# Reworked hand-over from the first graph layer to the attention layer: memory layout of the attention pools, per-engine ordering edges, and split mask and feature loads

A Trainium2 kernel in Tile, reviewed for correctness before it was run.

## The reference

~~~python
import numpy as np
import jax
import jax.numpy as jnp
def _softmax(x, axis=-1):
    return jax.nn.softmax(x, axis=axis)
def _gelu(x):
    return jax.nn.gelu(x, approximate=True)
def _silu(x):
    return jax.nn.silu(x)
def _sigmoid(x):
    return jax.nn.sigmoid(x)
def _layernorm(x, axis=-1, eps=1e-5):
    m = jnp.mean(x, axis=axis, keepdims=True)
    v = jnp.var(x, axis=axis, keepdims=True)
    return (x - m) / jnp.sqrt(v + eps)
def _scatter_add(tgt, idx, src, axis=0):
    return tgt.at[idx].add(src)
def _segment_sum(src, seg, n):
    return jax.ops.segment_sum(src, seg, n)
kernel_name = 'mk_adj_preln_d2_adj_1024_ccf1ec'
def setup_inputs(seed: int = 0):
    np.random.seed(seed)
    _w = jnp.asarray
    def _rec_inputs():
        import jax
        import jax.numpy as jnp
        _gk = jax.random.key(seed)
        x = 0.5 + 0.2887 * jax.random.normal(jax.random.fold_in(_gk, 1), (3327, 1024), jnp.float32)
        _a = jax.random.bernoulli(jax.random.fold_in(_gk, 2), 0.00480914, (3327, 3327))
        _a = jnp.logical_or(_a, jnp.swapaxes(_a, -1, -2))
        _a = jnp.logical_or(_a, jnp.eye(3327, dtype=bool))
        _af = _a.astype(jnp.float32)
        _af = _af * jax.random.uniform(jax.random.fold_in(_gk, 3), (3327, 3327), jnp.float32, 0.05, 1)
        adj = _af
        return x, adj
    x, adj = _rec_inputs()
    def _L0_gnn_setup():
        import jax, jax.numpy as jnp
        import numpy as np
        NBITS = 4
        N_NODES = 8192
        IN_F = 1024
        OUT_F = 1024
        def _act_quant(x, alpha, b):
            n = float(2 ** b - 1)
            xd = x / alpha
            xc = jnp.minimum(xd, 1.0)
            xq = jnp.round(xc * n) / n
            return xq * alpha
        def _weight_quant(w, alpha, b):
            n = float(2 ** b - 1)
            wd = w / alpha
            wc = jnp.clip(wd, -1.0, 1.0)
            wq = jnp.round(jnp.abs(wc) * n) / n * jnp.sign(wc)
            return wq * alpha
        key = jax.random.key(seed)
        k1, k2, k3 = jax.random.split(key, 3)
        stdv = 1.0 / np.sqrt(OUT_F)
        inp = {'input': jax.random.uniform(k1, (N_NODES, IN_F), dtype=jnp.float32), 'adj': jax.random.uniform(k2, (N_NODES, N_NODES), dtype=jnp.float32), 'adj_scaling_factor': jnp.float32(2.0), 'weight': jax.random.uniform(k3, (IN_F, OUT_F), minval=-stdv, maxval=stdv, dtype=jnp.float32), 'wgt_alpha': jnp.float32(3.0), 'act_alpha': jnp.float32(1.0), 'act_alpha2': jnp.float32(1.0)}
        return inp
    _L0_gnn_all = _L0_gnn_setup()
    _L0_gnn_in = {k: v for k, v in _L0_gnn_all.items() if k in ('adj_scaling_factor', 'weight', 'wgt_alpha', 'act_alpha', 'act_alpha2', )}
    del _L0_gnn_all
    def _L1_gnn_setup():
        import jax, jax.numpy as jnp
        import numpy as np
        ALPHA = 0.2
        NEG = -9000000000000000.0
        N, NFEAT, NHID, NHEADS = (4096, 1024, 64, 8)
        EMB = NHID * NHEADS
        key = jax.random.key(seed)
        ks = jax.random.split(key, 16)
        x = jax.random.normal(ks[0], (N, NFEAT), dtype=jnp.float32)
        adj = (jax.random.uniform(ks[1], (N, N)) < 0.01).astype(jnp.float32)
        adj = jnp.maximum(adj, jnp.eye(N, dtype=jnp.float32))
        s = 0.05
        W = jax.random.normal(ks[2], (NHEADS, NFEAT, NHID), dtype=jnp.float32) * s
        a1 = jax.random.normal(ks[3], (NHEADS, NHID), dtype=jnp.float32) * s
        a2 = jax.random.normal(ks[4], (NHEADS, NHID), dtype=jnp.float32) * s
        W1 = jax.random.normal(ks[5], (EMB // 2, EMB), dtype=jnp.float32) * s
        b1 = jnp.zeros((EMB // 2,), dtype=jnp.float32)
        W2 = jax.random.normal(ks[6], (NFEAT // 4, EMB // 2), dtype=jnp.float32) * s
        b2 = jnp.zeros((NFEAT // 4,), dtype=jnp.float32)
        W3 = jax.random.normal(ks[7], (NFEAT // 2, NFEAT // 4), dtype=jnp.float32) * s
        b3 = jnp.zeros((NFEAT // 2,), dtype=jnp.float32)
        W4 = jax.random.normal(ks[8], (NFEAT, NFEAT // 2), dtype=jnp.float32) * s
        b4 = jnp.zeros((NFEAT,), dtype=jnp.float32)
        return {'x': x, 'adj': adj, 'W': W, 'a1': a1, 'a2': a2, 'W1': W1, 'b1': b1, 'W2': W2, 'b2': b2, 'W3': W3, 'b3': b3, 'W4': W4, 'b4': b4}
    _L1_gnn_all = _L1_gnn_setup()
    _L1_gnn_in = {k: v for k, v in _L1_gnn_all.items() if k in ('W', 'a1', 'a2', 'W1', 'b1', 'W2', 'b2', 'W3', 'b3', 'W4', 'b4', )}
    del _L1_gnn_all
    return {
        "x": x,
        "adj": adj,
        "L0_gnn_adj_scaling_factor": _L0_gnn_in["adj_scaling_factor"],
        "L0_gnn_weight": _L0_gnn_in["weight"],
        "L0_gnn_wgt_alpha": _L0_gnn_in["wgt_alpha"],
        "L0_gnn_act_alpha": _L0_gnn_in["act_alpha"],
        "L0_gnn_act_alpha2": _L0_gnn_in["act_alpha2"],
        "L1_gnn_W": _L1_gnn_in["W"],
        "L1_gnn_a1": _L1_gnn_in["a1"],
        "L1_gnn_a2": _L1_gnn_in["a2"],
        "L1_gnn_W1": _L1_gnn_in["W1"],
        "L1_gnn_b1": _L1_gnn_in["b1"],
        "L1_gnn_W2": _L1_gnn_in["W2"],
        "L1_gnn_b2": _L1_gnn_in["b2"],
        "L1_gnn_W3": _L1_gnn_in["W3"],
        "L1_gnn_b3": _L1_gnn_in["b3"],
        "L1_gnn_W4": _L1_gnn_in["W4"],
        "L1_gnn_b4": _L1_gnn_in["b4"],
    }
def reference(x, adj, L0_gnn_adj_scaling_factor, L0_gnn_weight, L0_gnn_wgt_alpha, L0_gnn_act_alpha, L0_gnn_act_alpha2, L1_gnn_W, L1_gnn_a1, L1_gnn_a2, L1_gnn_W1, L1_gnn_b1, L1_gnn_W2, L1_gnn_b2, L1_gnn_W3, L1_gnn_b3, L1_gnn_W4, L1_gnn_b4):
    import jax
    import jax.numpy as jnp
    def _L0_gnn_ref(input, adj, adj_scaling_factor, weight, wgt_alpha, act_alpha, act_alpha2):
        import jax, jax.numpy as jnp
        import numpy as np
        NBITS = 4
        N_NODES = 8192
        IN_F = 1024
        OUT_F = 1024
        def _act_quant(x, alpha, b):
            n = float(2 ** b - 1)
            xd = x / alpha
            xc = jnp.minimum(xd, 1.0)
            xq = jnp.round(xc * n) / n
            return xq * alpha
        def _weight_quant(w, alpha, b):
            n = float(2 ** b - 1)
            wd = w / alpha
            wc = jnp.clip(wd, -1.0, 1.0)
            wq = jnp.round(jnp.abs(wc) * n) / n * jnp.sign(wc)
            return wq * alpha
        bit = NBITS
        wb = bit - 1
        mean = jax.lax.stop_gradient(jnp.mean(weight))
        std = jax.lax.stop_gradient(jnp.std(weight, ddof=1))
        w_norm = (weight - mean) / std
        weight_q = _weight_quant(w_norm, wgt_alpha, wb)
        x = _act_quant(input, act_alpha, bit)
        wgt_delta = wgt_alpha / (2 ** (bit - 1) - 1)
        act_delta = act_alpha / (2 ** bit - 1)
        support = jnp.matmul(x / act_delta, weight_q / wgt_delta)
        support = support * act_delta * wgt_delta
        support = jax.nn.relu(support)
        support_q = _act_quant(support, act_alpha2, bit)
        support_delta = act_alpha2 / (2 ** bit - 1)
        output = jnp.matmul(adj / adj_scaling_factor, support_q / support_delta)
        return output * adj_scaling_factor * support_delta
    def _L1_gnn_ref(x, adj, W, a1, a2, W1, b1, W2, b2, W3, b3, W4, b4):
        import jax, jax.numpy as jnp
        import numpy as np
        ALPHA = 0.2
        NEG = -9000000000000000.0
        N, NFEAT, NHID, NHEADS = (4096, 1024, 64, 8)
        EMB = NHID * NHEADS
        Wh = jnp.einsum('nf,hfd->hnd', x, W)
        e_src = jnp.einsum('hnd,hd->hn', Wh, a1)
        e_dst = jnp.einsum('hnd,hd->hn', Wh, a2)
        e = jax.nn.leaky_relu(e_src[:, :, None] + e_dst[:, None, :], ALPHA)
        e = jnp.where(adj[None] > 0, e, NEG)
        att = jax.nn.softmax(e, axis=-1)
        h = jnp.einsum('hnm,hmd->hnd', att, Wh)
        h = jax.nn.elu(h)
        enc = jnp.transpose(h, (1, 0, 2)).reshape(x.shape[0], -1)
        out = jax.nn.relu(enc @ W1.T + b1)
        out = jax.nn.relu(out @ W2.T + b2)
        out = jax.nn.relu(out @ W3.T + b3)
        out = out @ W4.T + b4
        return out
    h = jnp.maximum(_layernorm(x, axis=-1), 0.0)
    x = x + _L0_gnn_ref(h, adj, L0_gnn_adj_scaling_factor, L0_gnn_weight, L0_gnn_wgt_alpha, L0_gnn_act_alpha, L0_gnn_act_alpha2)
    h = jnp.maximum(_layernorm(x, axis=-1), 0.0)
    x = x + _L1_gnn_ref(h, adj, L1_gnn_W, L1_gnn_a1, L1_gnn_a2, L1_gnn_W1, L1_gnn_b1, L1_gnn_W2, L1_gnn_b2, L1_gnn_W3, L1_gnn_b3, L1_gnn_W4, L1_gnn_b4)
    return x
~~~

## The kernel before

This version passed the check below.

Parts that the change does not touch are left out, as marked.

~~~python
from contextlib import ExitStack, nullcontext
import concourse.bass as bass
import concourse.tile as tile
from concourse import mybir
from concourse._compat import with_exitstack
from concourse.masks import make_identity
F32 = mybir.dt.float32
BF16 = mybir.dt.bfloat16
F32R = mybir.dt.float32r
U8 = mybir.dt.uint8
U16 = mybir.dt.uint16
U32 = mybir.dt.uint32
F8 = mybir.dt.float8e4
I8 = mybir.dt.int8
AF = mybir.ActivationFunctionType
ALU = mybir.AluOpType
AX = mybir.AxisListType
PSUM = bass.MemoryType.PSUM
DRAM = bass.MemoryType.DRAM
P = 128
N = 3327
T = (N + P - 1) // P
NP = T * P
TH = T // 2
F = 1024
KF = F // P
FC = F // 512
NH = 8
HD = 64
EMB = NH * HD
HC = HD + 1
FW = 6 * HC
EDGE = 64
BIG = 2.0**60
D1, D2, D3 = 256, 256, 512
EPS = 1e-5
SLOPE = 0.2
ROUND = 12582912.0
QA = 15.0
QW = 7.0
SUBS = [range(0, 7), range(7, 13), range(13, 20), range(20, 26)]
PARTS = SUBS
GROUPS = [(0, 1), (2, 3), (4, 5), (6,), (7, 8), (9, 10), (11, 12)]
BATCHES = {12: 0, T - 3: 13}
GT = 2
WORDS = T * 4 * HC
def rows_of(t):
    return min(P, N - t * P)
def row_pieces(t):
    n = rows_of(t)
    m = n - n % 16
    return [r for r in (slice(0, m), slice(m, n)) if r.stop > r.start]
@with_exitstack
def two_layer_kernel(
# ... lines 55 to 76 left out
):
    nc = tc.nc
    const = ctx.enter_context(tc.tile_pool(name="const", bufs=1))
    dram = ctx.enter_context(tc.tile_pool(name="dram", bufs=1, space=DRAM))
    small = ctx.enter_context(tc.tile_pool(name="small", bufs=4))
    ident = const.tile([P, P], F32, name="ident")
    make_identity(nc, ident)
    ident_b = const.tile([P, P], BF16, name="ident_b")
    nc.vector.tensor_copy(ident_b, ident)
    x1_d = dram.tile([NP, F], F32, name="x1_d")
    mask_d = dram.tile([T, P, T, P], U8, name="mask_d")
    feat_d = dram.tile([T, NH, P, FW], BF16, name="feat_d")
    src_d = [dram.tile([NH, len(sub) * P], F32, name=f"src_d{i}") for i, sub in enumerate(SUBS)]
    enc_d = dram.tile([2, NP, EMB], U16, name="enc_d")
    const.tile([P, 160], F32, name="gap")
    ndst = const.tile([P, T, NH], F32, name="ndst")
    large_dst = const.tile([P, T, NH], F32, name="large_dst")
    srcs = const.tile([P, T, NH], F32, name="srcs")
    ratio = const.tile([P, T, NH], F32, name="ratio")
    def reciprocal(t, name):
        r = const.tile([P, 1], F32, name=name)
        tc.keep_in_program_order(nc.vector.reciprocal(r, t))
        return r
    def scaled(t, c, name):
        r = const.tile([P, 1], F32, name=name)
        nc.gpsimd.tensor_scalar(r, t, c, None, ALU.mult)
        return r
    def load_rows(dst, ap, t):
        if rows_of(t) < P:
            nc.gpsimd.memset(dst, 0.0)
        for r in row_pieces(t):
            nc.sync.dma_start(dst[r], ap[t * P + r.start : t * P + r.stop, :])
    def half_inverse(v, tag, pin=lambda ins: ins):
        s, r, q = (small.tile([P, 1], F32, tag=tag + c, name=tag + c) for c in "srq")
# ... lines 111 to 113 left out
        pin(nc.vector.reciprocal(r, q))
        return r
    def normalised(dst, src):
        stats = small.tile([P, FC, 6], F32, tag="stats", name="stats")
        for c in range(FC):
            nc.vector.bn_stats(stats[:, c, :], src[:, c * 512 : (c + 1) * 512])
        mv = small.tile([P, 2], F32, tag="mv", name="mv")
        nc.vector.bn_aggr(mv, stats.rearrange("p c s -> p (c s)"))
        ins = nc.vector.tensor_scalar(dst, src, mv[:, 0:1], 0.0, ALU.subtract, ALU.max)
        v = small.tile([P, 1], F32, tag="lnv", name="lnv")
        nc.vector.tensor_scalar(v, mv[:, 1:2], EPS, None, ALU.add)
        return ins, v
    def queue_behind(ins, other):
        tc.add_manual_dep(
            ins.ins,
            other.ins.name,
            mybir.DependencyInfo(mybir.DependencyClass.NoSync, mybir.DependencyReason.DATA),
            reason="queue_behind",
        )
    def halves_of_words(words):
        return words.bitcast(U16).rearrange("p (n two) -> p two n", two=2)
    def large(stack, name, shape, dtype=F32):
        pool = tc.tile_pool(name=name, bufs=1, side="right", reuse_waits="tile")
        return stack.enter_context(pool).tile(shape, dtype, name=name)
    with tc.tile_pool(name="at", bufs=2, reuse_waits="tile") as atp:
        turned = None
        def adjacency(t, js, mk, turned):
            nj = len(js)
            r = slice(js[0], js[0] + nj)
            at = atp.tile([P, 7, P], F32, tag="at", name="at", bufs=3)[:, :nj]
            if mk is None:
                mk = atp.tile([P, T, P], U8, tag="mk", name="mk")
            with tc.issue_after(turned.ins) if js is PARTS[0] and turned is not None else nullcontext():
                ins = nc.sync.dma_start(at, adj_t[t][:, r, :])
            if t == 0:
                tc.keep_in_program_order(ins)
            hi = atp.tile([P, 7, P], F32R, tag="hi", name="hi")[:, :nj]
            ins = nc.scalar.copy(hi, at)
            if t == 0:
                tc.keep_in_program_order(ins)
            lo = atp.tile([P, 7, P], F32R, tag="lo", name="lo")[:, :nj]
            nc.vector.tensor_tensor(lo, at, hi.bitcast(F32), ALU.subtract)
            ins = nc.vector.tensor_scalar(mk[:, r], at, 0.0, float(EDGE), ALU.is_gt, ALU.mult)
            if t == 0:
                tc.keep_in_program_order(ins)
            if js is PARTS[-1]:
                if t == T - 1:
                    nc.vector.memset(mk[:, :, rows_of(t) :], EDGE)
                nc.gpsimd.dma_start(mask_d[t], mk)
            return hi, lo, mk
        def adjacencies():
            for t in range(T):
                mk = None
                for js in PARTS:
                    hi, lo, mk = adjacency(t, js, mk, turned)
                    yield hi, lo
        columns = adjacencies()
        w_life = ExitStack()
        w = large(w_life, "w", [P, KF, F])
        with tc.tile_pool(name="s1", bufs=2, reuse_waits="tile") as s1, tc.tile_pool(
            name="s1_mm", bufs=3, space=PSUM, reuse_waits="tile"
        ) as mm_ps, tc.tile_pool(name="s1_tp", bufs=2, space=PSUM, reuse_waits="tile") as tp_ps:
            ones = s1.tile([P, P], F32, name="ones", bufs=1)
            nc.gpsimd.memset(ones, 1.0)
            nth = s1.tile([P, P], F32, name="nth", bufs=1)
            nc.gpsimd.memset(nth, 1.0 / P)
            w_int = s1.tile([P, KF, F], BF16, name="w_int", bufs=1)
            w_stats = s1.tile([P, 2 + 4 * (KF - 2), 3], F32, name="w_stats", bufs=1)
            def pin(ins):
                tc.keep_in_program_order(ins)
            def small_ps(name):
                return mm_ps.tile([P, F], F32, tag="mm", name=name)
            row = const.tile([1, 4], F32, name="row")
# ... lines 187 to 189 left out
            def load(t0):
                xs = s1.tile([P, GT, F], F32, name="xs", bufs=3)
                for q in range(GT):
                    rows[t0 + q] = xs[:, q]
                return lambda q: load_rows(xs[:, q], x, t0 + q)
            def load_pair(t0):
                part = load(t0)
# ... lines 197 to 199 left out
            def half_stats(t, c):
                if c == 0:
                    stats[t] = s1.tile([P, FC, 6], F32, name="stats1", bufs=4)
                pin(nc.vector.bn_stats(stats[t][:, c, :], rows[t][:, c * 512 : (c + 1) * 512]))
            def aggregate(t):
                if t // GT not in mvs:
                    mvs[t // GT] = s1.tile([P, GT, 2], F32, name="mv", bufs=3)
# ... lines 207 to 212 left out
            def measure_on_scalar(mean, squares, src, name):
                junk = s1.tile([P, F], BF16, tag="xq", name="junk", bufs=3)
                total, nmean = (s1.tile([P, 1], F32, name=name + c, bufs=1) for c in "tm")
                pin(nc.scalar.activation(junk, src, AF.Copy, accum_out=total))
                pin(nc.scalar.activation(nmean, total, AF.Copy, scale=-1.0 / F))
                pin(nc.scalar.activation(mean, total, AF.Copy, scale=1.0 / F))
                yield
                junk = s1.tile([P, F], BF16, tag="xq", name="junk", bufs=3)
                pin(nc.scalar.activation(junk, src, AF.Square, bias=nmean, accum_out=squares))
                yield
            def normaliser(p, engine=nc.gpsimd):
                v, s, r, q, nb = (
                    small.tile([P, GT], F32, tag=f"l0{c}", name=f"l0{c}") for c in "vsrqb"
                )
                mv = mvs.pop(p)
                def own(ins):
                    if engine is nc.vector:
                        pin(ins)
# ... lines 231 to 247 left out
            def to_bytes(t):
                rs, nb = ready.pop(t)
                xbs[t] = s1.tile([P, F], U8, name="xb")
# ... lines 251 to 253 left out
            def quantise(t, engine=nc.vector):
                xq = xqs[t] = s1.tile([P, F], BF16, name="xq", bufs=3)
                pin(engine.tensor_scalar(xq, xbs.pop(t), QA, None, ALU.min))
                xqts[t] = s1.tile([P, KF, P], BF16, name="xqt", bufs=4)
                if not by_tensor(t):
                    nc.sync.dma_start_transpose(xqts[t], xqs.pop(t))
            def transpose(t):
                tps[t] = tp_ps.tile([P, KF, P], BF16, name="tp")
# ... lines 262 to 266 left out
            def product(t, c, k):
                if c == 0 and k == 0:
                    mms[t] = mm_ps.tile([P, F], F32, tag="mm", name="mm")
# ... lines 270 to 281 left out
            def support_bytes(t):
                sbs[t] = s1.tile([P, F], U8, tag="sb", name="sb", bufs=3)
                pin(nc.scalar.activation(sbs[t], mms.pop(t), AF.Relu, scale=to_s))
            def support(t, engine=nc.vector):
                pin(engine.tensor_scalar(s_int[t], sbs.pop(t), QA, None, ALU.min))
            loads = [load(t) for t in (0, 2, 4)]
# ... lines 288 to 294 left out
            BY_ACT = (0, 3)
# ... lines 296 to 306 left out
            def scale_and_bias(r, mean, factor, tag):
                b = small.tile([P, 1], F32, name=tag + "b", bufs=1)
# ... lines 309 to 313 left out
            every = const.tile([P, 4], F32, name="every")
# ... lines 315 to 319 left out
            to_q = const.tile([P, 1], F32, name="to_q")
# ... lines 321 to 336 left out
            to_s = const.tile([P, 1], F32, name="to_s")
# ... lines 338 to 345 left out
            w_mv = small.tile([P, 2], F32, name="w_mv")
# ... lines 347 to 350 left out
            dev = small.tile([P, 1], F32, name="w_dev")
# ... lines 352 to 355 left out
            mean = small.tile([P, 1], F32, name="w_mean")
            pin(nc.vector.tensor_copy(mean, ps[:, 0:1]))
            half_stats(1, 1)
            mvs[0] = s1.tile([P, GT, 2], F32, name="mv", bufs=3)
            aggregate(1)
            unbiased = F * F / (F * F - 1.0)
            sw, rw, qw, var = (small.tile([P, 1], F32, name=f"w{c}", bufs=1) for c in "srqv")
            pin(nc.scalar.activation(sw, ps2[:, 0:1], AF.Sqrt, scale=unbiased))
            pin(nc.vector.tensor_scalar(var, ps2[:, 0:1], unbiased, None, ALU.mult))
            v1, s1_, r1, q1 = (small.tile([P, 1], F32, name=f"x1{c}", bufs=1) for c in "vsrq")
# ... lines 366 to 373 left out
            def round_weight(c, k, engine=nc.scalar):
                r = slice(c * 512, (c + 1) * 512)
                wb = wbs[c, k] = s1.tile([P, 512], I8, name="wb", bufs=8)
                if engine is nc.vector:
                    pin(nc.vector.tensor_scalar(wb, w[:, k, r], mean, w_rs, ALU.subtract, ALU.mult))
                else:
                    pin(nc.scalar.activation(wb, w[:, k, r], AF.Identity, bias=w_nb, scale=w_rs))
            def clamp_weight(c, k, engine=nc.gpsimd):
                r = slice(c * 512, (c + 1) * 512)
                pin(engine.tensor_scalar(w_int[:, k, r], wbs.pop((c, k)), QW, -QW, ALU.min, ALU.max))
            def first(i):
                if i == 0:
                    pin(nc.vector.reciprocal(r1, s1_))
# ... lines 387 to 401 left out
            ORDER = """
# ... lines 403 to 432 left out
            V = nc.vector
# ... lines 434 to 490 left out
        with tc.tile_pool(name="wh", bufs=1, reuse_waits="tile") as whp, tc.tile_pool(
            name="s2", bufs=2, reuse_waits="tile"
        ) as s2, tc.tile_pool(name="mm", bufs=2, space=PSUM, reuse_waits="tile") as mm_ps, tc.tile_pool(
            name="s2_wh", bufs=2, space=PSUM, reuse_waits="tile"
        ) as wh_ps, tc.tile_pool(name="s2_sp", bufs=1, space=PSUM, reuse_waits="tile") as sp_ps, tc.tile_pool(
            name="s2_last", bufs=1, space=PSUM, reuse_waits="tile"
        ) as last_ps:
            whead = whp.tile([P, KF, EMB], F32, name="whead")
            a1_t = whp.tile([P, EMB], F32, name="a1_t")
            a2_t = whp.tile([P, EMB], F32, name="a2_t")
            def transposed_by_dma(y):
                ht = s2.tile([P, KF, P], F32, name="ht", bufs=1)
                parts = []
                for c in range(FC):
                    yh = s2.tile([P, 2, 512], U16, name="yh", bufs=2)
                    nc.scalar.copy(yh, halves_of_words(y[:, c * 512 : (c + 1) * 512]))
                    yht = s2.tile([P, KF, P], U16, name="yht", bufs=2)
# ... lines 508 to 517 left out
            def transposed_by_tensor(y):
                ht = s2.tile([P, KF, P], F32, name="ht", bufs=1)
                ends, copies = [], []
                for g in range(KF // 4):
                    tp = last_ps.tile([P, 4, P], F32, tag="last", name="tp2")
# ... lines 523 to 529 left out
            def heads(t, ht, r, own=None):
                if t == T - 1:
                    whm = last_ps.tile([P, EMB], F32, tag="last", name="whm")
                else:
                    whm = wh_ps.tile([P, EMB], F32, name="whm")
# ... lines 535 to 542 left out
                wht = s2.tile([P, EMB], F32, name="wht", bufs=1)
                ins = taken = nc.scalar.activation(wht, whm, AF.Copy, scale=r)
                if t < T - 2:
                    tc.keep_in_program_order(ins)
                src = srcs[:, t]
                dst = small.tile([P, NH], F32, name="dst")
                for a_t, e in ((a1_t, src), (a2_t, dst)):
                    prod = s2.tile([P, EMB], F32, name="prod", bufs=1)
                    products.append(nc.vector.tensor_tensor(prod, wht, a_t, ALU.mult))
                    nc.vector.tensor_reduce(
                        e, prod.rearrange("p (h d) -> p h d", d=HD), AX.X, ALU.add
                    )
                nc.vector.tensor_scalar(ndst[:, t], dst, -1.0, None, ALU.mult)
                nc.vector.tensor_scalar(large_dst[:, t], dst, BIG, None, ALU.mult)
                powers = [nc.scalar.activation(ratio[:, t], src, AF.Exp, scale=1.0 - SLOPE)]
                if t in BATCHES:
                    sp = sp_ps.tile([P, EMB], F32, name="sp")
                    first = BATCHES[t]
                    n = (t + 1 - first) * NH
                    nc.tensor.transpose(
                        sp[:n, :P], srcs[:, first : t + 1].rearrange("p t h -> p (t h)"), ident
                    )
                    srct = s2.tile([P, P], F32, name="srct")
                    nc.scalar.copy(srct[:n], sp[:n, :P])
                    for u in range(first, t + 1):
                        d, sub = next((d, sub) for d, sub in zip(src_d, SUBS) if u in sub)
                        nc.gpsimd.dma_start(
                            d[:, (u - sub[0]) * P : (u - sub[0] + 1) * P],
                            srct[(u - first) * NH : (u - first + 1) * NH],
                        )
                ft = s2.tile([P, NH, 2, HC], F32, name="ft", bufs=1)
                wh3 = wht.rearrange("p (h d) -> p h d", d=HD)
                for q, slope in enumerate((1.0, SLOPE)):
                    powers.append(nc.scalar.activation(ft[:, :, q, HD], dst, AF.Exp, scale=slope))
                    scaled = nc.vector.tensor_tensor(
                        ft[:, :, q, :HD], wh3, ft[:, :, q, HD:].to_broadcast([P, NH, HD]), ALU.mult
                    )
                fw = s2.tile([P, NH, 2, 3, HC], BF16, name="fw", bufs=1)
# ... lines 581 to 583 left out
                lows = nc.vector.tensor_tensor(fw[:, :, :, 2], ft, fw[:, :, :, 1], ALU.subtract)
                if own is not None:
                    nc.scalar.copy(own[:, t], fw[:, 0].rearrange("p q s c -> p (q s c)"))
                nc.gpsimd.dma_start(
                    feat_d[t].rearrange("h p c -> p h c"), fw.rearrange("p h q s c -> p h (q s c)")
                )
                return of_k, products, lows, powers, highs, taken
            before = None
            for t in range(T):
                xt = s2.tile([P, F], F32, name="xt2")
                with tc.issue_after(turned.ins) if turned is not None else nullcontext():
                    load_rows(xt, x, t)
                mm = mm_ps.tile([P, F], F32, tag="mm", name="mm2")
                for js in PARTS:
                    hi, lo = part
                    part = next(columns, None)
                    if js is PARTS[-1] and before is not None and t < T - 1:
                        heads(*before)
                    for q, j in enumerate(js):
                        for which in (hi, lo):
                            for c in range(FC):
                                nc.tensor.matmul(
                                    mm[:, c * 512 : (c + 1) * 512],
                                    which[:, q, :],
                                    s_int[j][:, c * 512 : (c + 1) * 512],
                                    start=(j == 0 and which is hi),
                                    stop=(j == T - 1 and which is lo),
                                )
                if t == 0:
                    for dst, ap in (
                        (whead, w_heads.rearrange("(k p) e -> p k e", p=P)),
                        (a1_t, a1.partition_broadcast(P)),
                        (a2_t, a2.partition_broadcast(P)),
                    ):
                        tc.keep_in_program_order(nc.sync.dma_start(dst, ap))
                y = s2.tile([P, F], F32, name="y", bufs=1)
                nc.scalar.activation(y, mm, AF.Copy, scale=r_asf)
                resumed = nc.vector.tensor_scalar(y, y, asf_t, sup_delta, ALU.mult, ALU.mult)
                nc.vector.tensor_tensor(xt, xt, y, ALU.add)
                nc.gpsimd.dma_start(x1_d[t * P : (t + 1) * P, :], xt)
                _, v = normalised(y, xt)
                r = half_inverse(v, "ln")
                lacking = nc.vector.tensor_scalar(r, r, 2.0, None, ALU.mult)
                if t == T - 1:
                    break
                ht, turned = transposed_by_dma(y)
                before = t, ht, r
            supp.close()
            wide = ctx.enter_context(ExitStack())
            masks = [None] * 3 + [large(wide, "mask3", [P, len(SUBS[3]), T, P], U8)]
            early = ExitStack()
            for si in (2, 1):
                masks[si] = large(early, f"mask{si}", [P, len(SUBS[si]), T, P], U8)
            f_even = large(early, "f_even", [P, T, FW], BF16)
            masks[0] = large(early, "mask0", [P, len(SUBS[0]), T, P], U8)
            of_k, *_ = heads(*before, own=f_even)
            ht, turns, copies = transposed_by_tensor(y)
            queue_behind(turns[0][0], of_k[-1])
            last = heads(T - 1, ht, r, own=f_even)
    attends = [(h, si) for h in range(NH) for si in range(len(SUBS))]
    steps = [(i, g) for i in range(len(attends)) for g in range(len(GROUPS))]
    AHEAD = 2
    BY_VECTOR = (6,)
    with tc.tile_pool(name="srow0", bufs=1, reuse_waits="tile") as srow0, tc.tile_pool(
        name="over", bufs=3, reuse_waits="tile"
    ) as overp, tc.tile_pool(name="sel", bufs=6, reuse_waits="tile") as selp, tc.tile_pool(
        name="srow1", bufs=1, reuse_waits="tile"
    ) as srow1, tc.tile_pool(name="f1", bufs=1, reuse_waits="tile") as f1p, tc.tile_pool(
        name="s3", bufs=1, reuse_waits="tile"
    ) as s3, tc.tile_pool(
        name="s3_acc", bufs=7, space=PSUM, reuse_waits="tile"
    ) as acc_ps, tc.tile_pool(name="s3_m", bufs=1, space=PSUM, reuse_waits="tile") as m_ps:
        f_odd = f1p.tile([P, T, FW], BF16, name="f_odd")
        def pin(ins):
            tc.keep_in_program_order(ins)
            return ins
        def load_features(h, js):
            r = slice(js[0], js[-1] + 1)
            nc.sync.dma_start((f_odd if h % 2 else f_even)[:, r], feat_d[r, h].rearrange("t p c -> p t c"))
        def load_mask(si):
            for b, t in enumerate(SUBS[si]):
                ins = nc.sync.dma_start(masks[si][:, b], mask_d[t])
            return ins
        srows = {}
        def load_src(i):
            h, si = attends[i]
            nb = len(SUBS[si])
            srows[i] = (srow1 if i % 2 else srow0).tile([P, 7, P], F32, tag="srow", name="srow")[:, :nb]
            return nc.sync.dma_start(
                srows[i].rearrange("p b i -> p (b i)"), src_d[si][h].partition_broadcast(P)
            )
        def last_src():
            first = max(BATCHES) + 1
            n = (T - first) * NH
            sp = m_ps.tile([P, 512], F32, tag="mps", name="sp2")
            nc.tensor.transpose(sp[:n, :P], srcs[:, first:].rearrange("p t h -> p (t h)"), ident)
            srct = s3.tile([P, P], F32, name="srct2")
            nc.scalar.copy(srct[:n], sp[:n, :P])
            for u in range(first, T):
                at = u - SUBS[-1][0]
                nc.gpsimd.dma_start(
                    src_d[-1][:, at * P : (at + 1) * P], srct[(u - first) * NH : (u - first + 1) * NH]
                )
        chosen = {}
        def select(n):
            i, g = steps[n]
            h, si = attends[i]
            nb = len(SUBS[si])
            mask = masks[si].bitcast(U32)
            for pair in GROUPS[g]:
                over = overp.tile([P, 7, 2, P], U8, tag="over", name="over")[:, :nb]
                for q in range(2):
                    j = 2 * pair + q
                    if pair in BY_VECTOR:
                        pin(
                            nc.vector.tensor_scalar(
                                over[:, :, q], srows[i], ndst[:, j, h : h + 1], 255.0, ALU.is_gt, ALU.mult
                            )
                        )
                    else:
                        pin(
                            nc.scalar.activation(
                                over[:, :, q], srows[i], AF.Relu, bias=large_dst[:, j, h : h + 1], scale=BIG
                            )
                        )
                sel = selp.tile([P, 2, 7, 2, P], U8, tag="sel", name="sel")
                up, dn = (sel[:, q, :nb].bitcast(U32) for q in range(2))
                of_pair = mask[:, :, 2 * pair : 2 * pair + 2]
                pin(nc.vector.tensor_tensor(up, over.bitcast(U32), of_pair, ALU.bitwise_and))
                pin(nc.vector.tensor_tensor(dn, up, of_pair, ALU.bitwise_xor))
                chosen[i, pair] = sel.bitcast(F8)
        accs = {}
        def sums(n):
            i, g = steps[n]
            h, si = attends[i]
            f = f_odd if h % 2 else f_even
            for b in range(len(SUBS[si])):
                if g == 0:
                    accs[i, b] = acc_ps.tile([P, FW], F32, tag="acc", name="acc")
                for pair in GROUPS[g]:
                    for q in range(2):
                        j = 2 * pair + q
                        for s in range(2):
                            r = slice(s * FW // 2, (s + 1) * FW // 2)
                            pin(
                                nc.tensor.matmul(
                                    accs[i, b][:, r],
                                    chosen[i, pair][:, s, b, q],
                                    f[:, j, r],
                                    start=(j == 0 and s == 0),
                                    stop=(j == T - 1 and s == 1),
                                )
                            )
        def closing(i):
            h, si = attends[i]
            sub = SUBS[si]
            nb = len(sub)
            su = s3.tile([P, 7, 2, HC], F32, tag="su", name="su", bufs=2)
            up, dn = su[:, :nb, 0], su[:, :nb, 1]
            for b, t in enumerate(sub):
                pin(
                    nc.vector.tensor_reduce(
                        su[:, b], accs.pop((i, b)).rearrange("p (q s c) -> p q c s", q=2, s=3), AX.X, ALU.add
                    )
                )
                pin(
                    nc.vector.scalar_tensor_tensor(
                        up[:, b], up[:, b], ratio[:, t, h : h + 1], dn[:, b], ALU.mult, ALU.add
                    )
                )
            rs = small.tile([P, 7, 1], F32, tag="rs", name="rs")
            pin(nc.vector.reciprocal(rs[:, :nb], up[:, :, HD:]))
            yield
            ht = s3.tile([P, 7, HD], F32, tag="ht3", name="ht3", bufs=2)
            for b in range(nb):
                pin(nc.scalar.activation(ht[:, b], up[:, b, :HD], AF.Copy, scale=rs[:, b]))
            ex = s3.tile([P, 7, HD], F32, tag="ex", name="ex")
            pin(nc.scalar.activation(ex[:, :nb], ht[:, :nb], AF.Relu, scale=-1.0))
            pin(nc.scalar.activation(ex[:, :nb], ex[:, :nb], AF.Exp, scale=-1.0))
            yield
            pin(
                nc.vector.scalar_tensor_tensor(
                    ht[:, :nb], ex[:, :nb], -1.0, ht[:, :nb], ALU.add, ALU.max
                )
            )
            yield
            eh = s3.tile([P, 7, HD], F32, tag="ex", name="eh").rearrange("p b d -> p (b d)")
            eh = eh.bitcast(U16).rearrange("p (q n) -> p q n", q=2)[:, :, : nb * HD]
            pin(nc.scalar.copy(eh, halves_of_words(ht[:, :nb].rearrange("p b d -> p (b d)"))))
            for q in range(2):
                nc.gpsimd.dma_start(
                    enc_d[q, sub[0] * P : (sub[-1] + 1) * P, h * HD : (h + 1) * HD].rearrange(
                        "(b p) d -> p b d", p=P
                    ),
                    eh[:, q].rearrange("p (b d) -> p b d", d=HD),
                )
            yield
        load_src(0)
        load_mask(0)
        load_features(0, range(T - 2))
        load_src(1)
        load_mask(1)
        load_mask(2)
        load_mask(3)
        load_features(1, range(T))
        select(0)
        select(1)
        closed = None
        first_group = iter(())
        for n, (i, g) in enumerate(steps):
            if n + AHEAD < len(steps):
                select(n + AHEAD)
            if g == 0 and i % len(SUBS) == 0 and 0 < i < len(attends) - len(SUBS):
                load_features(attends[i][0] + 1, range(T))
            if g == len(GROUPS) - AHEAD and i + 2 < len(attends):
                load_src(i + 2)
            if (i, g) == (0, 2):
                last_src()
            if (i, g) == (len(attends) - 1, 0):
                early.close()
                mlp = ctx.enter_context(ExitStack())
                def nodes(name):
                    n = large(mlp, name, [P, WORDS])
                    return (
                        n[:, : 4 * EMB].bitcast(U16).rearrange("p (q r) -> p q r", q=2),
                        n[:, 4 * EMB : 4 * (EMB + F)].rearrange("p (q e) -> p q e", q=4),
# ... lines 810 to 820 left out
                def weight(ap, k, m):
                    at = next(w_at)
                    wt = weights[:, at : at + k * m].rearrange("p (k m) -> p k m", k=k)
                    nc.sync.dma_start(wt, ap.rearrange("(k p) m -> p k m", p=P))
                    return wt
                def by_feature(enc, cols):
                    k = EMB // P
                    return enc[:, :, : k * cols].rearrange("p q (k c) -> p q k c", k=k)
                def load_encoded(i, tiles):
                    rows = slice(tiles[0] * P, (tiles[-1] + 1) * P)
                    for q in range(2):
                        nc.sync.dma_start_transpose(
                            by_feature(enc_x1[i][0], rows.stop - rows.start)[:, q], enc_d[q, rows]
                        )
                def load_x1(i, tiles):
                    for q, t in enumerate(tiles):
                        nc.sync.dma_start(enc_x1[i][1][:, q, :], x1_d[t * P : (t + 1) * P, :])
                load_encoded(0, range(0, 4))
                load_x1(0, range(0, 4))
                w1 = weight(w1t, EMB // P, D1)
                with nc.allow_non_contiguous_dma(reason="biases of a few hundred elements"):
                    for bb, ap in ((bb1, b1), (bb2, b2), (bb3, b3)):
                        m = ap.shape[0] // P
                        nc.sync.dma_start(bb[:, :m], ap.rearrange("(m p) -> p m", p=P))
                w2, w3 = weight(w2t, D1 // P, D2), weight(w3t, D2 // P, D3)
                w4 = weight(w4t, D3 // P, F)
                nc.sync.dma_start(bb4, b4.partition_broadcast(P))
                def first_layer():
                    for k in range(EMB // P):
# ... lines 850 to 853 left out
                    for m in range(D1 // P):
                        ps = m_ps.tile([P, 512], F32, tag="mps", name="h0_ps")
                        for k in range(EMB // P):
                            nc.tensor.matmul(
                                ps,
                                w1[:, k, m * P : (m + 1) * P],
# ... lines 860 to 863 left out
                            if k == EMB // P - 1:
                                nc.scalar.activation(
                                    h1_0[:, m], ps, AF.Relu, bias=bb1[:, m : m + 1]
                                )
                            yield
                first_group = first_layer()
            sums(n)
            if g == len(GROUPS) - 1:
                closed = closing(i)
                next(closed)
            elif closed is not None and g < 4:
                next(closed, None)
            if i == len(attends) - 1:
                for _ in range(2):
                    next(first_group, None)
        w4c = [[w4[:, 2 * k : 2 * k + 2, c * 512 : (c + 1) * 512] for c in range(FC)] for k in range(2)]
        t2, t3, t4 = (
            masks[3].rearrange("p b j i -> p (b j i)").bitcast(F32)[:, n * F : (n + 1) * F].rearrange(
                "p (k c) -> p k c", k=2
            )
# ... lines 884 to 903 left out
    with tc.tile_pool(name="s4", bufs=2, reuse_waits="tile") as s4, tc.tile_pool(
        name="s4_ps", bufs=4, space=PSUM, reuse_waits="tile"
    ) as ps_p, tc.tile_pool(name="s4_o", bufs=4, space=PSUM, reuse_waits="tile") as o_ps:
        enc_x1.append(nodes("nodes1"))
        groups = [range(t0, min(t0 + 4, T)) for t0 in range(0, T, 4)]
        def dense(xt, wt, bt, cols, tag, by_input=False):
            k_n, m_n = wt.shape[1], wt.shape[2] // P
            yt = s4.tile([P, m_n, 512], F32, tag=tag, name=tag)
            order = [(k, m) for m in range(m_n) for k in range(k_n)]
            pss = {}
            for k, m in sorted(order) if by_input else order:
                if k == 0:
                    pss[m] = ps_p.tile([P, 512], F32, tag="ps", name=f"{tag}_ps")
                ins = nc.tensor.matmul(
                    pss[m][:, :cols],
                    wt[:, k, m * P : (m + 1) * P],
# ... lines 920 to 923 left out
                if by_input:
                    tc.keep_in_program_order(ins)
                if k == k_n - 1:
                    nc.scalar.activation(
                        yt[:, m, :cols], pss[m][:, :cols], AF.Relu, bias=bt[:, m : m + 1]
                    )
            return yt
        def joined(g):
            load_encoded(g % 2, groups[g])
            xt = s4.tile([P, EMB // P, 512], F32, name="enct")
            n = len(groups[g]) * P
            for k in range(EMB // P):
                nc.scalar.copy(halves_of_words(xt[:, k, :n]), by_feature(enc_x1[g % 2][0], n)[:, :, k])
            return xt
        sums = enct0.rearrange("p k c -> p (k c)").rearrange(
            "p (s k t i) -> p s k t i", s=4, k=2, t=2
        )
# ... lines 941 to 957 left out
        def rows_out(tiles, x1, of, q, gaps):
# ... lines 959 to 964 left out
            yo = [s4.tile([P, F], F32, name="yo", bufs=3) for _ in tiles]
# ... lines 966 to 970 left out
            kept = {b: s4.tile([P, 512], F32, name="p" + b, bufs=1) for b in "16"}
            for n, b in enumerate("1426753"):
                st, mv = of[b]
                ps = o_ps.tile([P, 512], F32, tag="o", name="o")
# ... lines 975 to 1018 left out
def kernel(**inputs):
# ... lines 1020 to 1047 left out
    for name, v in given.items():
        v = np.ascontiguousarray(v)
        arrays[f"in_{name}"] = v
        args.append(
            nc.dram_tensor(f"in_{name}", v.shape, mybir.dt.from_np(v.dtype), kind="ExternalInput").ap()
        )
    args.append(nc.dram_tensor("out_0", (N, F), F32, kind="ExternalOutput").ap())
# ... lines 1055 to 1058 left out
~~~

## The change

The change starts attention while the last node tile of the first layer is still being closed. The `over` pool, `srow0`, each `sel` slot and `srow1` are each laid exactly over one 3584-byte slot of the closed adjacency pool, and the first mask is loaded in halves, so the first two selections can run before the last tile is taken out of PSUM. On TensorE the first three groups of sums alternate with the last tiles' projection matmuls and transposes. Attention instructions now follow each other through one chain of edges per engine instead of the global program-order pin.

~~~diff
--- before.py
+++ after.py
@@ -87,9 +87,9 @@
     mask_d = dram.tile([T, P, T, P], U8, name="mask_d")
     feat_d = dram.tile([T, NH, P, FW], BF16, name="feat_d")
     src_d = [dram.tile([NH, len(sub) * P], F32, name=f"src_d{i}") for i, sub in enumerate(SUBS)]
     enc_d = dram.tile([2, NP, EMB], U16, name="enc_d")
-    const.tile([P, 160], F32, name="gap")
+    const.tile([P, 32], F32, name="gap")
     ndst = const.tile([P, T, NH], F32, name="ndst")
     large_dst = const.tile([P, T, NH], F32, name="large_dst")
     srcs = const.tile([P, T, NH], F32, name="srcs")
     ratio = const.tile([P, T, NH], F32, name="ratio")
@@ -141,9 +141,9 @@
             nj = len(js)
             r = slice(js[0], js[0] + nj)
             at = atp.tile([P, 7, P], F32, tag="at", name="at", bufs=3)[:, :nj]
             if mk is None:
-                mk = atp.tile([P, T, P], U8, tag="mk", name="mk")
+                mk = atp.tile([P, T + 2, P], U8, tag="mk", name="mk")[:, :T]
             with tc.issue_after(turned.ins) if js is PARTS[0] and turned is not None else nullcontext():
                 ins = nc.sync.dma_start(at, adj_t[t][:, r, :])
             if t == 0:
                 tc.keep_in_program_order(ins)
@@ -616,9 +616,9 @@
                         (a2_t, a2.partition_broadcast(P)),
                     ):
                         tc.keep_in_program_order(nc.sync.dma_start(dst, ap))
                 y = s2.tile([P, F], F32, name="y", bufs=1)
-                nc.scalar.activation(y, mm, AF.Copy, scale=r_asf)
+                emptied = nc.scalar.activation(y, mm, AF.Copy, scale=r_asf)
                 resumed = nc.vector.tensor_scalar(y, y, asf_t, sup_delta, ALU.mult, ALU.mult)
                 nc.vector.tensor_tensor(xt, xt, y, ALU.add)
                 nc.gpsimd.dma_start(x1_d[t * P : (t + 1) * P, :], xt)
                 _, v = normalised(y, xt)
@@ -637,33 +637,38 @@
             f_even = large(early, "f_even", [P, T, FW], BF16)
             masks[0] = large(early, "mask0", [P, len(SUBS[0]), T, P], U8)
             of_k, *_ = heads(*before, own=f_even)
             ht, turns, copies = transposed_by_tensor(y)
-            queue_behind(turns[0][0], of_k[-1])
-            last = heads(T - 1, ht, r, own=f_even)
+            last_of_k, *_ = heads(T - 1, ht, r, own=f_even)
     attends = [(h, si) for h in range(NH) for si in range(len(SUBS))]
     steps = [(i, g) for i in range(len(attends)) for g in range(len(GROUPS))]
     AHEAD = 2
     BY_VECTOR = (6,)
-    with tc.tile_pool(name="srow0", bufs=1, reuse_waits="tile") as srow0, tc.tile_pool(
-        name="over", bufs=3, reuse_waits="tile"
-    ) as overp, tc.tile_pool(name="sel", bufs=6, reuse_waits="tile") as selp, tc.tile_pool(
+    with tc.tile_pool(name="over", bufs=2, reuse_waits="tile") as overp, tc.tile_pool(
+        name="srow0", bufs=1, reuse_waits="tile"
+    ) as srow0, tc.tile_pool(name="sel", bufs=6, reuse_waits="tile") as selp, tc.tile_pool(
         name="srow1", bufs=1, reuse_waits="tile"
     ) as srow1, tc.tile_pool(name="f1", bufs=1, reuse_waits="tile") as f1p, tc.tile_pool(
         name="s3", bufs=1, reuse_waits="tile"
     ) as s3, tc.tile_pool(
         name="s3_acc", bufs=7, space=PSUM, reuse_waits="tile"
     ) as acc_ps, tc.tile_pool(name="s3_m", bufs=1, space=PSUM, reuse_waits="tile") as m_ps:
         f_odd = f1p.tile([P, T, FW], BF16, name="f_odd")
+        latest = {}
         def pin(ins):
-            tc.keep_in_program_order(ins)
+            engine = ins.ins.engine
+            if engine in latest:
+                queue_behind(ins, latest[engine])
+            latest[engine] = ins
             return ins
         def load_features(h, js):
             r = slice(js[0], js[-1] + 1)
-            nc.sync.dma_start((f_odd if h % 2 else f_even)[:, r], feat_d[r, h].rearrange("t p c -> p t c"))
-        def load_mask(si):
+            return nc.sync.dma_start(
+                (f_odd if h % 2 else f_even)[:, r], feat_d[r, h].rearrange("t p c -> p t c")
+            )
+        def load_mask(si, js=slice(0, T)):
             for b, t in enumerate(SUBS[si]):
-                ins = nc.sync.dma_start(masks[si][:, b], mask_d[t])
+                ins = nc.sync.dma_start(masks[si][:, b, js], mask_d[t][:, js])
             return ins
         srows = {}
         def load_src(i):
             h, si = attends[i]
@@ -685,8 +690,9 @@
                     src_d[-1][:, at * P : (at + 1) * P], srct[(u - first) * NH : (u - first + 1) * NH]
                 )
         chosen = {}
         def select(n):
+            ends = {}
             i, g = steps[n]
             h, si = attends[i]
             nb = len(SUBS[si])
             mask = masks[si].bitcast(U32)
@@ -700,41 +706,43 @@
                                 over[:, :, q], srows[i], ndst[:, j, h : h + 1], 255.0, ALU.is_gt, ALU.mult
                             )
                         )
                     else:
-                        pin(
+                        ends["scalar"] = pin(
                             nc.scalar.activation(
                                 over[:, :, q], srows[i], AF.Relu, bias=large_dst[:, j, h : h + 1], scale=BIG
                             )
                         )
                 sel = selp.tile([P, 2, 7, 2, P], U8, tag="sel", name="sel")
                 up, dn = (sel[:, q, :nb].bitcast(U32) for q in range(2))
                 of_pair = mask[:, :, 2 * pair : 2 * pair + 2]
                 pin(nc.vector.tensor_tensor(up, over.bitcast(U32), of_pair, ALU.bitwise_and))
-                pin(nc.vector.tensor_tensor(dn, up, of_pair, ALU.bitwise_xor))
+                ends["vector"] = pin(nc.vector.tensor_tensor(dn, up, of_pair, ALU.bitwise_xor))
                 chosen[i, pair] = sel.bitcast(F8)
+            return ends
         accs = {}
         def sums(n):
             i, g = steps[n]
             h, si = attends[i]
             f = f_odd if h % 2 else f_even
+            of_group = []
             for b in range(len(SUBS[si])):
                 if g == 0:
                     accs[i, b] = acc_ps.tile([P, FW], F32, tag="acc", name="acc")
                 for pair in GROUPS[g]:
                     for q in range(2):
                         j = 2 * pair + q
                         for s in range(2):
                             r = slice(s * FW // 2, (s + 1) * FW // 2)
-                            pin(
-                                nc.tensor.matmul(
-                                    accs[i, b][:, r],
-                                    chosen[i, pair][:, s, b, q],
-                                    f[:, j, r],
-                                    start=(j == 0 and s == 0),
-                                    stop=(j == T - 1 and s == 1),
-                                )
+                            ins = nc.tensor.matmul(
+                                accs[i, b][:, r],
+                                chosen[i, pair][:, s, b, q],
+                                f[:, j, r],
+                                start=(j == 0 and s == 0),
+                                stop=(j == T - 1 and s == 1),
                             )
+                            of_group.append(pin(ins))
+            return of_group[0], of_group[-1]
         def closing(i):
             h, si = attends[i]
             sub = SUBS[si]
             nb = len(sub)
@@ -777,18 +785,30 @@
                     ),
                     eh[:, q].rearrange("p (b d) -> p b d", d=HD),
                 )
             yield
-        load_src(0)
-        load_mask(0)
-        load_features(0, range(T - 2))
-        load_src(1)
-        load_mask(1)
-        load_mask(2)
-        load_mask(3)
-        load_features(1, range(T))
+        ins = load_mask(0, slice(0, TH))
+        with tc.issue_after(ins.ins):
+            ins = load_src(0)
+        queue_behind(turned, ins)
+        with tc.issue_after(turned.ins):
+            load_features(0, range(7))
+            ins = load_mask(0, slice(TH, T))
+        with tc.issue_after(ins.ins):
+            load_features(0, range(7, 20))
+            load_features(0, range(20, T - 2))
+            load_src(1)
+            load_mask(1)
+            load_mask(2)
+            ins = load_mask(3)
+        with tc.issue_after(ins.ins):
+            load_features(1, range(T - 2))
+            load_features(1, range(T - 2, T))
         select(0)
-        select(1)
+        ends = select(1)
+        queue_behind(emptied, ends["scalar"])
+        queue_behind(resumed, ends["vector"])
+        turn = [(of_k[-1], turns[0][0]), (turns[-1][1], last_of_k[0]), (last_of_k[-1], None)]
         closed = None
         first_group = iter(())
         for n, (i, g) in enumerate(steps):
             if n + AHEAD < len(steps):
@@ -796,9 +816,9 @@
             if g == 0 and i % len(SUBS) == 0 and 0 < i < len(attends) - len(SUBS):
                 load_features(attends[i][0] + 1, range(T))
             if g == len(GROUPS) - AHEAD and i + 2 < len(attends):
                 load_src(i + 2)
-            if (i, g) == (0, 2):
+            if (i, g) == (1, 0):
                 last_src()
             if (i, g) == (len(attends) - 1, 0):
                 early.close()
                 mlp = ctx.enter_context(ExitStack())
@@ -866,9 +886,13 @@
                                     h1_0[:, m], ps, AF.Relu, bias=bb1[:, m : m + 1]
                                 )
                             yield
                 first_group = first_layer()
-            sums(n)
+            first, last = sums(n)
+            if n < len(turn):
+                queue_behind(first, turn[n][0])
+                if turn[n][1] is not None:
+                    queue_behind(turn[n][1], last)
             if g == len(GROUPS) - 1:
                 closed = closing(i)
                 next(closed)
             elif closed is not None and g < 4:
~~~

## The check

The check is the build for the chip, then a run in the instruction-level simulator with its race detector on. The run must end, and the outputs must be finite and agree with the reference within bounds. The ways it can end:

A. it passes
B. a data race: two accesses to the same memory (SBUF, PSUM or DRAM) that nothing orders, a PSUM bank conflict among them
C. a semaphore race: a wait that different increments can meet, or an increment or clear that is not ordered with a wait and can change what the wait sees
D. deadlock or hang: instructions wait on each other for ever, whether the build finds the cycle, the simulator stops, or the run times out
E. NaN or inf turns up in an output or on the way
F. wrong values: finite, but they differ from the reference by more than the check allows
G. a read of memory that was never written or still holds another tile's data, or an access out of bounds
H. the build refuses the kernel: no space, an operand or instruction that the hardware rules do not allow, or a check of the builder such as low-precision accumulation
I. the chip stops the program with an error

## The review, before the run

The main risk is a cycle. Several edges make instructions traced early (`turned`, `emptied`, `resumed`, `turns[0][0]`, `last_of_k[0]`) wait for instructions traced later.

**Sync queue.** The order is the first half of `load_mask(0)`, then `load_src(0)`, then `turned` of tile 24.
- `load_src(0)` needs `src_d[0]`, stored by the batch at tile 12. It also needs its slot, last held by an `at` part of tile 25.
- Those `at` parts wait for `hi`/`lo` and `mk` slots, adjacency matmuls and an earlier mask store. PARTS[0] of tile 25 is traced in iteration 24, behind `turned` of tile 23, and the later parts carry no such edge.
- Only tile 25's `xt` load is behind `turned` of tile 24, and it feeds the vector add rather than the matmuls. No cycle.

**ScalarE and VectorE.** `emptied` and `resumed` wait for `select(1)`.
- Selections 0 and 1 use pairs 0 to 3, so tiles 0 to 7. `TH` is 13, so the first mask half covers them.
- They take four of six `sel` slots, lying over `at`, `mk` and `hi` slots, so at most they wait for tile 25's earlier adjacency matmuls and mask store. None of these needs `emptied`.
- `y` has one slot. Tile 24's `y` is released by the scalar copies into `yh`, which do not wait for `turned`.
- `over` drops to two slots. ScalarE writes wait for the AND two pairs back, and that AND needs no later ScalarE work.

**TensorE.** The order is `of_k` of tile 24, sums 0, transposes, sums 1, `last_of_k`, sums 2.
- The seven accumulators cover the banks of `mm` (4), `s2_wh` (2) and `s2_sp` (1). The transposes and tile 25's projection use `s2_last`, the eighth bank, so they do not compete.
- Sums 0 needs `emptied` for two banks and tile 24's `taken` for another. Neither is behind sums 0.
- Sums 1 needs only `select(1)` and features 4 to 7, loaded behind `turned`.
- `select(3)` reuses a `sel` slot after sums 0, and nothing before sums 1 needs it.

**Space.** `gap` shrinks by 512 bytes and two `mk` slots grow by 256 each, so the first-phase footprint is unchanged. Nine slots of 3584 bytes make 32256. The new `over` (2×1792), `srow0`, six `sel` and `srow1` also make 32256. `f_odd` (20280) fits over the `wh` pool (20480). The attention side ends lower than before.

**Shapes and uninitialised bytes.** `mk` is sliced to `[:, :T]`, so the two extra columns are never read or stored. Mask halves have equal shapes on both sides and together cover 0 to 26. Features 0 to 23 come by three loads, and 24 and 25 by `own`. `f_odd` is covered by `range(T - 2)` and `range(T - 2, T)`.

**Moved `last_src`.** It is traced at (1, 0). The first reader of `src_d[3]` is `load_src(3)`, traced at (1, 5), so the read still follows the write. `load_src(2)` uses tiles 13 to 19, stored at tile 23.

**Same-engine edges.** Every `queue_behind` pair sits on one engine, so NoSync is the right class. The place deserving least trust is the new `pin`. It draws a NoSync edge between neighbours that also have a true dependence, such as `up` then `dn`, or the two `ex` activations. The Trainium skill's VectorE page says same-engine read-after-write needs a semaphore. The code is safe if the manual edge adds to the tracked dependence rather than replacing it; recording an extra ordering edge should not weaken data tracking.

**Lost global pin.** Attention matmuls no longer carry the global pin that the pinned `dense` matmuls of the last phase keep. PSUM reuse and data still order them.

**PSUM flags.** The chain keeps `start=(j == 0 and s == 0)` ahead of the second half in the same bank.

**Numerics.** No arithmetic changes.

**Names.** `first` and `last` are rebound only after their earlier use. `ends["scalar"]` exists for `select(1)`, since pair 6 is not in it.

Chances: A 75, B 6, C 1, D 10, E 1, F 1, G 2, H 4, I 0.

Forecast: A

## The result

The version passed the check.

## An earlier try

An earlier version of this change deadlocked:

~~~text
DeadlockException: Deadlock detected!
Tile srow_7245 (needed by I-7246, InstDMACopy from kernel.py::673) is waiting for a slot of tag 'srow' (without tag= or offset=, a tile's tag is its name) of pool 'srow0' (bufs=1); all of that tag's slots are held by srow_6861.
If the tiles on a line above must be live at the same time, raise bufs= for their tag or give some of them another tag.
  line 1075, in kernel: with tile.TileContext(nc) as tc:
~~~

From that version to this one:

~~~diff
--- before.py
+++ after.py
@@ -647,20 +647,24 @@
         name="srow0", bufs=1, reuse_waits="tile"
     ) as srow0, tc.tile_pool(name="sel", bufs=6, reuse_waits="tile") as selp, tc.tile_pool(
         name="srow1", bufs=1, reuse_waits="tile"
     ) as srow1, tc.tile_pool(name="f1", bufs=1, reuse_waits="tile") as f1p, tc.tile_pool(
         name="s3", bufs=1, reuse_waits="tile"
     ) as s3, tc.tile_pool(
         name="s3_acc", bufs=7, space=PSUM, reuse_waits="tile"
     ) as acc_ps, tc.tile_pool(name="s3_m", bufs=1, space=PSUM, reuse_waits="tile") as m_ps:
         f_odd = f1p.tile([P, T, FW], BF16, name="f_odd")
+        latest = {}
         def pin(ins):
-            tc.keep_in_program_order(ins)
+            engine = ins.ins.engine
+            if engine in latest:
+                queue_behind(ins, latest[engine])
+            latest[engine] = ins
             return ins
         def load_features(h, js):
             r = slice(js[0], js[-1] + 1)
             return nc.sync.dma_start(
                 (f_odd if h % 2 else f_even)[:, r], feat_d[r, h].rearrange("t p c -> p t c")
             )
         def load_mask(si, js=slice(0, T)):
             for b, t in enumerate(SUBS[si]):
                 ins = nc.sync.dma_start(masks[si][:, b, js], mask_d[t][:, js])
~~~

## Why

**The earlier try decides what mattered.** The printed difference between the deadlocked version and this one is `pin` alone.

In code order, the holder comes first and the waiter second. Counting names and instructions after `srow_6861`:
- 34 for the loads.
- 90 for selections 0 to 7, which is 15 pairs of two tiles and four instructions each.
- 259 for sums 0 to 4, which is 252 matmuls and seven `acc` tiles.

That makes 383, so `srow_7245` is the next name. This assumes tiles and instructions share one counter. The holder is then `load_src(0)`, traced before the loop, and the waiter is `load_src(2)`, traced at (0, 5).

With one `srow0` slot, `load_src(2)` waits until selections 0 to 6 have read `srows[0]`. That wait is the design. The deadlock means some of those reads could never be issued.

**Why the new `pin` frees them.** Four lines draw edges that hold early-traced instructions behind attention:
- `queue_behind(turned, ins)`
- `queue_behind(emptied, ends["scalar"])`
- `queue_behind(resumed, ends["vector"])`
- `queue_behind(turn[n][1], last)`

If the old pin also ordered attention behind those instructions, or behind work that needs them, such an edge closes a cycle. With `if engine in latest:`, the first attention instruction of each engine gets no predecessor from `pin`. Later ones get only the previous attention instruction of that engine.

The report does not print the rest of the cycle, and the exact rule of `keep_in_program_order` is not shown. Whether it ran through pinned instructions in left-out lines, or through an order across engines, is not settled.

**ScalarE, VectorE and PSUM.** Selections 0 to 2 cover six pairs and fill `bufs=6` of `sel`. Pair 6 must wait for sums 0. By the order of the pools, sums 0 needs the banks that `emptied` frees. Of the attention work, `emptied` waits only for selections 0 and 1, which take four `sel` tiles, so it can run before sums 0.

Had it been tied to `select(4)`, a cycle would follow (not run). The write of pair 8 into `over` needs pair 6's AND, which needs sums 0, which needs `emptied`.

**First mask half.** `load_mask(0, slice(0, TH))` brings tiles 0 to 12, and selections 0 and 1 use tiles 0 to 7. The second half sits behind `turned`. A first half of fewer than eight tiles would make `resumed` wait for bytes queued behind `turned` (not run).

**TensorE.** `turn` puts `of_k[-1]`, sums 0, the transposes, sums 1, the last projection and sums 2 in one line. The transposes and that projection use `last_ps`, the eighth bank, while the accumulators take seven.

**Space and values.** `gap` gives back 128 × 4 = 512 bytes, and two `mk` slots take 2 × 256. The slice `[:, :T]` keeps the extra columns out of every access. The three feature loads cover tiles 0 to 23 and `own` writes 24 and 25. `last_src()` at (1, 0) still precedes `load_src(3)` at (1, 5). No arithmetic changed.

**Not settled.** No run leaves out a single edge, the `mk` padding or the pool order, so the need for each is read from code.

## On a chip

The pass leaves open whether the chip reaches the intended overlap, since Tile orders instructions by a cost model and no hardware timing is shown. The Trainium skill's VectorE page reports stale reads between back-to-back dependent Vector instructions with no semaphore between them; the simulator run reported no race there, but nothing shown ran on a chip.

## The review in hindsight

The forecast was right. The step that decided it was the walk along each queue: selections 0 and 1 take "four of six `sel` slots", need only tiles 0 to 7, and none of their inputs needs `emptied`. Together with "Neither is behind sums 0", this answered most of the deadlock suspicion on the three compute engines; the review still left deadlock a chance of 10.

There is one omission. The review gave `pin` the least trust, but for its NoSync edges, and under "Lost global pin" it treated the dropped program order only as something given up. The earlier try shows that replacing it is what let the build succeed. The hint was in the code: attention was pinned in program order, while the new edges ask early-traced instructions to wait for it.

## What to carry to other kernels

When edges are added that hold an early-traced instruction behind a later one, check every existing program-order pin on the instructions involved; in the earlier try the old pin together with the rest of the change deadlocked, and with a chain among the later instructions alone in its place the version passed. A deadlock report that names a one-slot tile may show only where the queue stopped: find the holder's readers and ask what keeps them from issuing before adding slots. Then count slots and banks up to the instruction an edge waits for, as with six `sel` slots and seven accumulators here.
